# A change to a kernel

A Trainium2 kernel in Tile for eight cores. Each change is traced through the code before it is run; then its result is given, and at the end why.

## The reference

~~~python
import numpy as np
import jax
import jax.numpy as jnp
def _softmax(x, axis=-1):
    return jax.nn.softmax(x, axis=axis)
def _gelu(x):
    return jax.nn.gelu(x, approximate=True)
def _silu(x):
    return jax.nn.silu(x)
def _sigmoid(x):
    return jax.nn.sigmoid(x)
def _layernorm(x, axis=-1, eps=1e-05):
    m = jnp.mean(x, axis=axis, keepdims=True)
    v = jnp.var(x, axis=axis, keepdims=True)
    return (x - m) / jnp.sqrt(v + eps)
def _scatter_add(tgt, idx, src, axis=0):
    return tgt.at[idx].add(src)
def _segment_sum(src, seg, n):
    return jax.ops.segment_sum(src, seg, n)
kernel_name = 'mk_flamingo_gated_d1_seqx_r4_a6f72b'
def setup_float32(seed: int=0):
    np.random.seed(seed)
    _w = jnp.asarray
    def _rec_inputs():
        import jax
        import jax.numpy as jnp
        _rk = jax.random.key(0)
        x = -7.109e-05 + 0.9999 * jax.random.normal(jax.random.fold_in(_rk, 1), (4, 512, 512), jnp.float32)
        _lenS = 512 - jax.random.randint(jax.random.fold_in(_rk, 7), (4,), 0, max(1, 512 // 4) + 1, jnp.int32)
        _lenS2 = 512 - jax.random.randint(jax.random.fold_in(_rk, 8), (4,), 0, max(1, 512 // 4) + 1, jnp.int32)
        _ctx_512P = jax.random.normal(jax.random.fold_in(_rk, 11), (4, 16, 128), jnp.float32)
        _ctx_512c = jax.random.dirichlet(jax.random.fold_in(_rk, 511), 0.3 * jnp.ones((16,), jnp.float32), (4, 512))
        _ctx_512t = jnp.einsum('bsk,bkd->bsd', _ctx_512c, _ctx_512P)
        _ctx_512t = _ctx_512t * jax.lax.rsqrt(jnp.mean(jnp.square(_ctx_512t)) + 1e-12) * 0.953939
        ctx_512 = 2.81802e-05 + 1.00001 * (_ctx_512t + 0.3 * jax.random.normal(jax.random.fold_in(_rk, 611), (4, 512, 128), jnp.float32))
        _g = jax.random.normal(jax.random.fold_in(_rk, 9001), (2, 1), jnp.float32)
        _g = jnp.sign(_g) * jnp.maximum(jnp.abs(_g), 1.0) + (_g == 0) * 1.0
        g_xattn = _g[0]
        g_ffn = _g[1]
        return (x, ctx_512, g_xattn, g_ffn)
    x, ctx_512, g_xattn, g_ffn = _rec_inputs()
    def _L0_xattn_setup():
        import jax, jax.numpy as jnp
        import numpy as np
        EPS = 1e-06
        IMAGE_DIMS = 512
        key = jax.random.key(0)
        k1, k2, k3 = jax.random.split(key, 3)
        B, I, J, D = (16, 512, 512, 128)
        p = jax.random.normal(k1, (B, I, J), dtype=jnp.float32)
        k_v = jax.random.normal(k2, (B, J, D), dtype=jnp.float32)
        W_k = jax.random.normal(k3, (D, D), dtype=jnp.float32) * (1.0 / np.sqrt(D))
        b_k = jnp.zeros((D,), dtype=jnp.float32)
        ln_gamma = jnp.ones((J,), dtype=jnp.float32)
        ln_beta = jnp.zeros((J,), dtype=jnp.float32)
        return {'p': p, 'k_v': k_v, 'W_k': W_k, 'b_k': b_k, 'ln_gamma': ln_gamma, 'ln_beta': ln_beta}
    _L0_xattn_all = _L0_xattn_setup()
    _L0_xattn_in = {k: v for k, v in _L0_xattn_all.items() if k in ('W_k', 'b_k', 'ln_gamma', 'ln_beta')}
    del _L0_xattn_all
    def _L0_ffn_setup():
        import jax, jax.numpy as jnp
        import numpy as np
        B, S, H = (2, 256, 512)
        E, K, F = (8, 2, 352)
        N_SHARED = 2
        FS = F * N_SHARED
        ROUTED_SCALE = 1.0
        def _swiglu_mlp(x, wg, wu, wd):
            return jax.nn.silu(x @ wg.T) * (x @ wu.T) @ wd.T
        key = jax.random.key(0)
        ks = jax.random.split(key, 8)
        def w(k, shape, fan_in):
            return jax.random.normal(k, shape, jnp.float32) * (1.0 / np.sqrt(fan_in))
        return {'hidden_states': jax.random.normal(ks[0], (B, S, H), jnp.float32), 'gate_weight': w(ks[1], (E, H), H), 'w_gate': w(ks[2], (E, F, H), H), 'w_up': w(ks[3], (E, F, H), H), 'w_down': w(ks[4], (E, H, F), F), 'sw_gate': w(ks[5], (FS, H), H), 'sw_up': w(ks[6], (FS, H), H), 'sw_down': w(ks[7], (H, FS), FS)}
    _L0_ffn_all = _L0_ffn_setup()
    _L0_ffn_in = {k: v for k, v in _L0_ffn_all.items() if k in ('gate_weight', 'w_gate', 'w_up', 'w_down', 'sw_gate', 'sw_up', 'sw_down')}
    del _L0_ffn_all
    return {'x': x, 'ctx_512': ctx_512, 'g_xattn': g_xattn, 'g_ffn': g_ffn, 'L0_xattn_W_k': _L0_xattn_in['W_k'], 'L0_xattn_b_k': _L0_xattn_in['b_k'], 'L0_xattn_ln_gamma': _L0_xattn_in['ln_gamma'], 'L0_xattn_ln_beta': _L0_xattn_in['ln_beta'], 'L0_ffn_gate_weight': _L0_ffn_in['gate_weight'], 'L0_ffn_w_gate': _L0_ffn_in['w_gate'], 'L0_ffn_w_up': _L0_ffn_in['w_up'], 'L0_ffn_w_down': _L0_ffn_in['w_down'], 'L0_ffn_sw_gate': _L0_ffn_in['sw_gate'], 'L0_ffn_sw_up': _L0_ffn_in['sw_up'], 'L0_ffn_sw_down': _L0_ffn_in['sw_down']}
def reference_float32(x, ctx_512, g_xattn, g_ffn, L0_xattn_W_k, L0_xattn_b_k, L0_xattn_ln_gamma, L0_xattn_ln_beta, L0_ffn_gate_weight, L0_ffn_w_gate, L0_ffn_w_up, L0_ffn_w_down, L0_ffn_sw_gate, L0_ffn_sw_up, L0_ffn_sw_down):
    import jax
    import jax.numpy as jnp
    def _L0_xattn_ref(p, k_v, W_k, b_k, ln_gamma, ln_beta):
        import jax, jax.numpy as jnp
        import numpy as np
        EPS = 1e-06
        IMAGE_DIMS = 512
        kv = k_v @ W_k.T + b_k
        out = jnp.einsum('bij,bjd->bid', p, kv)
        scale = IMAGE_DIMS ** (-0.5)
        sim = jnp.einsum('bid,bjd->bij', out, kv) * scale
        mu = jnp.mean(sim, axis=-1, keepdims=True)
        var = jnp.var(sim, axis=-1, keepdims=True)
        sim = (sim - mu) * jax.lax.rsqrt(var + EPS) * ln_gamma + ln_beta
        attn = jax.nn.softmax(sim, axis=-1)
        return attn
    def _L0_ffn_ref(hidden_states, gate_weight, w_gate, w_up, w_down, sw_gate, sw_up, sw_down):
        import jax, jax.numpy as jnp
        import numpy as np
        B, S, H = (2, 256, 512)
        E, K, F = (8, 2, 352)
        N_SHARED = 2
        FS = F * N_SHARED
        ROUTED_SCALE = 1.0
        def _swiglu_mlp(x, wg, wu, wd):
            return jax.nn.silu(x @ wg.T) * (x @ wu.T) @ wd.T
        b, s, h = hidden_states.shape
        x = hidden_states.reshape(-1, h)
        T = x.shape[0]
        logits = x.astype(jnp.float32) @ gate_weight.astype(jnp.float32).T
        scores = jax.nn.softmax(logits, axis=-1)
        topk_w, topk_idx = jax.lax.top_k(scores, K)
        topk_w = topk_w / (jnp.sum(topk_w, axis=-1, keepdims=True) + 1e-20)
        topk_w = topk_w * ROUTED_SCALE
        cw = jnp.zeros((T, E), jnp.float32).at[jnp.arange(T)[:, None], topk_idx].add(topk_w)
        g = jax.nn.silu(jnp.einsum('th,efh->tef', x, w_gate)) * jnp.einsum('th,efh->tef', x, w_up)
        expert_out = jnp.einsum('tef,ehf->teh', g, w_down)
        y = jnp.einsum('te,teh->th', cw, expert_out).reshape(b, s, h)
        y = y + _swiglu_mlp(x, sw_gate, sw_up, sw_down).reshape(b, s, h)
        return y
    x = x + jnp.tanh(g_xattn[0]) * _L0_xattn_ref(_layernorm(x, axis=-1), ctx_512, L0_xattn_W_k, L0_xattn_b_k, L0_xattn_ln_gamma, L0_xattn_ln_beta)
    x = x + jnp.tanh(g_ffn[0]) * _L0_ffn_ref(_layernorm(x, axis=-1), L0_ffn_gate_weight, L0_ffn_w_gate, L0_ffn_w_up, L0_ffn_w_down, L0_ffn_sw_gate, L0_ffn_sw_up, L0_ffn_sw_down)
    return x
_drawn_inputs = setup_float32
def setup_float32(seed=0):
    import zlib
    import numpy as np
    out = dict(_drawn_inputs(seed))
    spreads = {'L0_xattn_b_k': (0.0, 2.0),
     'L0_xattn_ln_gamma': (1.0, 0.6),
     'L0_xattn_ln_beta': (0.0, 2.0)}
    factors = {'ctx_512': 3.975, 'L0_xattn_W_k': 8.0}
    for name, (base, spread) in spreads.items():
        noise = np.random.default_rng([zlib.crc32(name.encode()), seed]).standard_normal(out[name].shape)
        drawn = base * np.exp(spread * noise) if base else spread * noise
        out[name] = jnp.asarray(drawn.astype(out[name].dtype))
    for name, factor in factors.items():
        out[name] = (out[name] * factor).astype(out[name].dtype)
    return out
def setup_inputs():
    return {k: jnp.asarray(v).astype(jnp.bfloat16) for k, v in setup_float32(0).items()}
def reference(**inputs):
    out = reference_float32(**{k: v.astype(jnp.float32) for k, v in inputs.items()})
    return jax.tree.map(lambda v: v.astype(jnp.bfloat16), out)
~~~

## The kernel

This version passes the check below.

~~~python
from concourse import bass, mybir
from concourse.libnrt import (
    PhysicalAddress,
    get_dma_mask_from_physical,
    logical_to_physical_core_id,
)
F32 = mybir.dt.float32
BF = mybir.dt.bfloat16
I32 = mybir.dt.int32
ALU = mybir.AluOpType
ACTF = mybir.ActivationFunctionType
AX = mybir.AxisListType
C8 = ("core_a", "core_b", "hbm")
E, CAP = 8, 128
ROUND = 128
FT = (128, 128, 96)
S512 = 512 ** -0.5
def input_shard_spec():
    return {
        "x": (("core_a", "core_b"), "hbm", None),
        "ctx_512": (("core_a", "core_b"), None, None),
        "L0_ffn_w_gate": (C8, None, None),
        "L0_ffn_w_up": (C8, None, None),
        "L0_ffn_w_down": (C8, None, None),
        "L0_ffn_sw_gate": ("hbm", ("core_a", "core_b")),
        "L0_ffn_sw_up": ("hbm", ("core_a", "core_b")),
        "L0_ffn_sw_down": (("core_a", "core_b"), "hbm"),
    }
def flat(ap):
    n = len(ap.shape) - 1
    names = " ".join("abcd"[:n])
    return ap.rearrange(f"p {names} -> p ({names})") if n > 1 else ap
def flat8(ap):
    n = len(ap.shape) - 2
    names = " ".join("abcd"[:n])
    return ap.rearrange(f"p r {names} -> p r ({names})") if n > 1 else ap
def kernel(tc, ins, outs):
    with tc.sbuf_pool(name="sb", bufs=1) as sb, tc.psum_pool(name="pm", bufs=1) as pmm, tc.manual_schedule():
        body(tc, ins, outs[0], sb, pmm)
def body(tc, ins, out, sb, pmm):
    nc = tc.nc
    V, S, G, PE, SP = nc.vector, nc.scalar, nc.gpsimd, nc.tensor, nc.sync
    def tile(shape, dt, name):
        return sb.tile(shape, dt, name=name)
    mm = [pmm.tile([128, 512], F32, name=f"mm{i}") for i in range(5)]
    tw = pmm.tile([128, 512], F32, name="tw")
    acc = [pmm.tile([128, 512], F32, name=f"acc{i}") for i in range(2)]
    turn = [0]
    def bank():
        turn[0] += 1
        return mm[turn[0] % 5]
    def bf(t):
        return t[:].bitcast(BF)
    x_sb = tile([128, 2, 512], BF, "x_sb")
    ctx_sb = tile([128, 4, 128], BF, "ctx_sb")
    w_sb = tile([128, 128], BF, "w_sb")
    gb = tile([1, 2, 512], BF, "gb")
    gx = tile([128, 2], BF, "gx")
    gw_sb = tile([8, 512], BF, "gw_sb")
    sg_sb = tile([88, 4, 128], BF, "sg_sb")
    su_sb = tile([88, 4, 128], BF, "su_sb")
    sd_sb = tile([128, 352], BF, "sd_sb")
    wg_sb = tile([128, 3, 512], BF, "wg_sb")
    wu_sb = tile([128, 3, 512], BF, "wu_sb")
    wd_sb = tile([128, 4, 352], BF, "wd_sb")
    SP.dma_start(out=ctx_sb[:], in_=ins["ctx_512"][0].rearrange("(p m) c -> p m c", m=4))
    SP.dma_start(out=x_sb[:], in_=ins["x"][0].rearrange("(i p) h -> p i h", p=128))
    SP.dma_start(out=sg_sb[:], in_=ins["L0_ffn_sw_gate"].rearrange("(p m) h -> p m h", m=4))
    SP.dma_start(out=su_sb[:], in_=ins["L0_ffn_sw_up"].rearrange("(p m) h -> p m h", m=4))
    SP.dma_start(out=gb[:, 0, :], in_=ins["L0_xattn_ln_gamma"][:].unsqueeze(0))
    SP.dma_start(out=gb[:, 1, :], in_=ins["L0_xattn_ln_beta"][:].unsqueeze(0))
    SP.dma_start(out=sd_sb[:], in_=ins["L0_ffn_sw_down"][:, :])
    for m in range(3):
        for dst, nm in ((wg_sb, "L0_ffn_w_gate"), (wu_sb, "L0_ffn_w_up")):
            SP.dma_start(out=dst[0:FT[m], m, :], in_=ins[nm][0, 128 * m:128 * m + FT[m], :])
    SP.dma_start(out=wd_sb[:], in_=ins["L0_ffn_w_down"][0].rearrange("(c p) f -> p c f", p=128))
    ident = tile([128, 128], BF, "ident")
    onesm = tile([128, 128], BF, "onesm")
    ones1 = tile([128, 128], BF, "ones1")
    neg1 = tile([1, 128], BF, "neg1")
    nhalf = tile([128, 1], F32, "nhalf")
    phalf = tile([128, 1], F32, "phalf")
    warm = tile([128, 1], F32, "warm")
    nonem = tile([128, 1], BF, "nonem")
    utri = tile([128, 128], BF, "utri")
    iota = tile([128, 512], F32, "iota")
    iotab = tile([128, CAP], BF, "iotab")
    iotah = tile([128, 512], mybir.dt.float16, "iotah")
    gT = tile([128, 3, E * CAP], BF, "gT")
    yT = tile([128, 4, 512 + CAP], BF, "yT")
    xs = tile([128, 4, E * CAP], BF, "xs")
    mS = tile([128, 2, 352], BF, "mS")
    mSD = tile([128, 384], BF, "mSD")
    sb_su = tile([128, 3, 256], BF, "su")
    mG = [tile([128, 4, 2, fm], BF, f"mG{m}") for m, fm in enumerate(FT)]
    mD = [tile([128, 384], BF, f"mD{h}") for h in range(4)]
    aS = tile([128, 8, 2, 352], BF, "aS")
    aSD = tile([128, 8, 3, 128], BF, "aSD")
    aGt = [tile([128, 64 * fm + 128 - fm], BF, f"aG{m}") for m, fm in enumerate(FT)]
    aG = [t[:, 0:64 * fm].rearrange("p (r f) -> p r f", r=8) for t, fm in zip(aGt, FT)]
    aD = [tile([128, 8, 3, 128], BF, f"aD{h}") for h in range(4)]
    o_sb = tile([128, 4, 256], BF, "o_sb")
    o_all = tile([128, 4, 8, 256], BF, "o_all")
    V.memset(ident[:], 0.0)
    V.memset(nhalf[:], -0.5)
    V.memset(phalf[:], 0.5)
    V.memset(onesm[:], 1.0 / 512)
    V.memset(nonem[:], -1.0 / 512)
    V.memset(ones1[:], 1.0)
    V.memset(neg1[:], -1.0)
    V.memset(acc[0][96:128, 128:192], 0.0)
    V.memset(aGt[2][:, 64 * 96:], 0.0)
    for n in (3, 4, 1):
        V.memset(mm[n][:], 0.0)
    S.activation(warm[:], nhalf[:], ACTF.Exp)
    for n in (2, 0):
        S.activation(mm[n][:], nhalf[:, 0:1].to_broadcast([128, 512]), ACTF.Copy, scale=0.0)
    G.affine_select(out=ident[:], in_=ident[:], compare_op=ALU.not_equal, fill=1.0, base=0,
                    pattern=[[-1, 128]], channel_multiplier=1)
    G.dma_start(out=w_sb[:], in_=ins["L0_xattn_W_k"][:, :])
    G.dma_start(out=gx[:, 0:1], in_=ins["g_xattn"][:].unsqueeze(0).to_broadcast([128, 1]))
    G.dma_start(out=gx[:, 1:2], in_=ins["g_ffn"][:].unsqueeze(0).to_broadcast([128, 1]))
    G.dma_start(out=gw_sb[:], in_=ins["L0_ffn_gate_weight"][:, :])
    pieces = [(flat(mS[:]), flat8(aS[:]))] + [(flat(mG[m][:]), aG[m]) for m in range(3)] + \
        [(mD[h][:], flat8(aD[h][:])) for h in range(2)] + [(mSD[:], flat8(aSD[:]))] + \
        [(mD[h][:], flat8(aD[h][:])) for h in range(2, 4)]
    with tc.collective(replica_groups=[list(range(8))], shared_outs=[a for _, a in pieces] + [o_all[:]],
                       sems=len(pieces) + 6) as cc:
        def gather(n):
            m_, a_ = pieces[n]
            inc = cc.remote_dma_broadcast_einops(a_, m_, remote_sem=cc.sems[n], repeat="R p f -> S p R f")
            cc.wait_inc(cc.sems[n], inc, acquire=[a_])
        for _ in range(17):
            PE.matmul(acc[1][:, 0:128], onesm[:], ones1[:], start=True, stop=True)
        xT = tile([128, 4, 256], BF, "xT")
        p_x = [bf(bank()), bf(bank())]
        xv = x_sb[:].rearrange("p i (q m) -> p i m q", m=4)
        def x_T(u):
            for m in range(2):
                for i in range(2):
                    PE.transpose(p_x[u][:, m * 256 + i * 128:m * 256 + i * 128 + 128], xv[:, i, 2 * u + m, :], ident[:])
            S.copy(xT[:, 2 * u:2 * u + 2, :].rearrange("p a b -> p (a b)"), p_x[u][:, 0:512])
        p_mean = bank()
        for m in range(4):
            PE.matmul(p_mean[:, 128:129], ctx_sb[:, m, :], nonem[:], start=(m == 0), stop=(m == 3))
        for m in range(4):
            PE.matmul(p_mean[:, 0:128], onesm[:], ctx_sb[:, m, :], start=(m == 0), stop=(m == 3))
        cmean = tile([128, 129], F32, "cmean")
        V.tensor_copy(cmean[:], p_mean[:, 0:129])
        p_c = bf(bank())
        for m in range(4):
            PE.transpose(p_c[:, m * 128:(m + 1) * 128], ctx_sb[:, m, :], ident[:])
        ctxcT = tile([128, 512], BF, "ctxcT")
        S.activation(ctxcT[:].rearrange("c (p m) -> c m p", m=4), p_c[:, 0:512].rearrange("c (m p) -> c m p", m=4),
                     ACTF.Identity, bias=cmean[:, 128:129])
        ctxc = tile([128, 4, 128], BF, "ctxc")
        V.tensor_tensor(ctxc[:], ctx_sb[:], cmean[:, 0:128].unsqueeze(1).to_broadcast([128, 4, 128]), ALU.subtract)
        x_T(0)
        p_a = bank()
        PE.matmul(p_a[:, 0:128], w_sb[:], w_sb[:], start=True, stop=True)
        a_sb = tile([128, 128], BF, "a_sb")
        V.tensor_copy(a_sb[:], p_a[:, 0:128])
        st = [tile([128, 6], F32, f"st{i}") for i in range(2)]
        mv = [tile([128, 2], F32, f"mv{i}") for i in range(2)]
        epsb = [tile([128, 1], F32, f"epsb{i}") for i in range(2)]
        m2 = [tile([128, 1], F32, f"m2{i}") for i in range(2)]
        nb = [tile([128, 1], F32, f"nb{i}") for i in range(2)]
        V.bn_stats(st[0][:], x_sb[:, 0, :])
        x_T(1)
        p_u, p_ac = mm[0], acc[0]
        PE.matmul(p_ac[:], a_sb[:], ctxcT[:], start=True, stop=True)
        acT = tile([128, 512], BF, "acT")
        V.tensor_copy(acT[:], p_ac[:])
        ngam, nbet = tile([128, 512], BF, "ngam"), mm[2]
        PE.matmul(mm[1][:], neg1[:], gb[:, 0, :], start=True, stop=True)
        S.copy(ngam[:], mm[1][:])
        for m in range(4):
            PE.matmul(p_u[:, 0:256], ctxc[:, m, :], xT[:, m, :], start=(m == 0), stop=(m == 3))
        uT = tile([128, 256], BF, "uT")
        V.tensor_copy(uT[:], p_u[:, 0:256])
        p = bf(tw)
        for q, t in enumerate((sg_sb, su_sb)):
            for m in range(4):
                o = q * 352 + m * 88
                PE.transpose(p[:, o:o + 88], t[:, m, :], ident[0:88, 0:88])
        S.copy(mS[:].rearrange("c q (p m) -> c q m p", m=4), p[:, 0:704].rearrange("c (q m p) -> c q m p", q=2, m=4))
        gather(0)
        PE.matmul(nbet[:], neg1[:], gb[:, 1, :], start=True, stop=True)
        acTg = tile([128, 512], BF, "acTg")
        V.tensor_tensor(acTg[:], p_ac[:], ngam[:], ALU.mult)
        tg = tile([128, 2], F32, "tg")
        S.activation(tg[:], gx[:], ACTF.Tanh)
        tgx, tgf = tg[:, 0:1], tg[:, 1:2]
        def stats(i):
            V.bn_aggr(mv[i][:], st[i][:])
            V.tensor_scalar(epsb[i][:], mv[i][:, 1:2], 1e-5, 512e-6, ALU.add, ALU.mult)
        stats(0)
        V.bn_stats(st[1][:], x_sb[:, 1, :])
        stats(1)
        def gate_up_T(m, t):
            fm = FT[m]
            p = bf(t)
            for k in range(4):
                for q, w in enumerate((wg_sb, wu_sb)):
                    o = (k * 2 + q) * fm
                    PE.transpose(p[:, o:o + fm], w[0:fm, m, k * 128:(k + 1) * 128], ident[0:fm, 0:fm])
            return flat(mG[m][:]), p[:, 0:8 * fm]
        def down_T(src, dst, t, o):
            p = bf(t)
            for m, fm in enumerate(FT):
                PE.transpose(p[0:fm, o + m * 128:o + (m + 1) * 128], src[:, 128 * m:128 * m + fm], ident[:])
            return dst[:], p[:, o:o + 384]
        p_s = [mm[3], mm[4]]
        p_g = [mm[1], mm[0]]
        p_w = mm[3]
        turn[0] = 0
        def spin(n, t=p_w):
            for _ in range(n):
                PE.matmul(t[:], a_sb[:], acT[:], start=True, stop=True)
        for t, w in ((p_s, acT), (p_g, acTg)):
            for i in range(2):
                PE.matmul(t[i][:], uT[:, i * 128:(i + 1) * 128], w[:], start=True, stop=True)
        dG = [gate_up_T(m, (acc[1], tw, acc[0])[m]) for m in range(3)]
        zt = [tile([128, 512], F32, f"zt{i}") for i in range(2)]
        ssq = [tile([128, 1], F32, f"ssq{i}") for i in range(2)]
        sd = [tile([128, 1], F32, f"sd{i}") for i in range(2)]
        r = [tile([128, 1], F32, f"r{i}") for i in range(2)]
        for i in range(2):
            S.activation(xs[:, i, 0:512], p_s[i][:], ACTF.Square, scale=S512, accum_out=ssq[i][:])
        for i in range(2):
            G.tensor_tensor(ssq[i][:], ssq[i][:], epsb[i][:], ALU.add)
            G.tensor_tensor(sd[i][:], ssq[i][:], phalf[:], ALU.pow)
            S.activation(zt[i][:], nbet[:], ACTF.Identity, scale=sd[i][:])
        V.tensor_copy(dG[0][0][:, 0:512], dG[0][1][:, 0:512])
        V.reciprocal(r[0][:], sd[0][:])
        V.tensor_copy(dG[0][0][:, 512:1024], dG[0][1][:, 512:1024])
        gather(1)
        G.affine_select(out=utri[:], in_=ones1[:], compare_op=ALU.is_gt, fill=0.0, base=0,
                        pattern=[[1, 128]], channel_multiplier=-1)
        G.iota(iota[:], pattern=[[1, 512]], base=0, channel_multiplier=0, allow_small_or_imprecise_dtypes=True)
        G.tensor_scalar_add(iotab[:], iota[:, 0:CAP], 1.0)
        G.tensor_copy(iotah[:], iota[:])
        ex = [tile([128, 512], F32, f"ex{i}") for i in range(2)]
        x2 = tile([128, 2, 512], F32, "x2")
        xhi = tile([128, 2, 512], BF, "xhi")
        xlo = tile([128, 2, 512], BF, "xlo")
        xhT = tile([128, 4, 256], BF, "xhT")
        xlT = tile([128, 4, 256], BF, "xlT")
        nmx = [tile([128, 1], F32, f"mx{i}") for i in range(2)]
        sm = [tile([128, 1], F32, f"sm{i}") for i in range(2)]
        rs = [tile([128, 1], F32, f"rs{i}") for i in range(2)]
        var = [tile([128, 1], F32, f"var{i}") for i in range(2)]
        r2 = [tile([128, 1], F32, f"r2{i}") for i in range(2)]
        nm = [tile([128, 1], F32, f"nm{i}") for i in range(2)]
        def top(i):
            V.tensor_tensor_reduce(zt[i][:], p_g[i][:], zt[i][:], r[i][:], 3.0e38, ALU.add, ALU.min, nmx[i][:])
            S.activation(ex[i][:], zt[i][:], ACTF.Exp, scale=-1.0, bias=nmx[i][:], accum_out=sm[i][:])
        def ratio(i):
            V.reciprocal(rs[i][:], sm[i][:])
            V.tensor_mul(rs[i][:], rs[i][:], tgx)
        def residual(i):
            V.scalar_tensor_tensor(x2[:, i, :], ex[i][:], rs[i][:], x_sb[:, i, :], ALU.mult, ALU.add)
        def square(i):
            S.activation(xs[:, 2 + i, 0:512], x2[:, i, :], ACTF.Square, scale=S512, bias=nb[i][:], accum_out=var[i][:])
        def rstd(i):
            G.tensor_scalar(r2[i][:], var[i][:], 1e-5, None, ALU.add)
            G.tensor_tensor(r2[i][:], r2[i][:], nhalf[:], ALU.pow)
        def norm(i):
            V.tensor_scalar(xhi[:, i, :], x2[:, i, :], m2[i][:], r2[i][:], ALU.subtract, ALU.mult)
        def norm32(i):
            S.activation(ex[i][:], x2[:, i, :], ACTF.Identity, scale=r2[i][:], bias=nm[i][:])
        def shift(i):
            V.scalar_tensor_tensor(nm[i][:], m2[i][:], -1.0, r2[i][:], ALU.mult, ALU.mult)
        p_h = [bf(bank()), bf(bank())]
        def xhi_T(i):
            for k in range(4):
                PE.transpose(p_h[i][:, k * 128:(k + 1) * 128], xhi[:, i, k * 128:(k + 1) * 128], ident[:])
        def xh_evac(i):
            V.tensor_copy(xhT[:, :, i * 128:(i + 1) * 128],
                          p_h[i][:, 0:512].rearrange("p (k t) -> p k t", k=4))
        def part(d, a, b):
            S.copy(d[0][:, a:b], d[1][:, a:b])
        dD = [down_T(wd_sb[:, h, :], mD[h], acc[1], 384 * h) for h in range(2)]
        spin(4)
        top(0)
        V.reciprocal(r[1][:], sd[1][:])
        top(1)
        for i in range(2):
            V.scalar_tensor_tensor(m2[i][:], tgx, 1.0 / 512, mv[i][:, 0:1], ALU.mult, ALU.add)
        for i in range(2):
            V.tensor_scalar(nb[i][:], m2[i][:], -S512, None, ALU.mult)
        dSD = down_T(sd_sb, mSD, mm[2], 512)
        part(dG[1], 0, 512)
        ratio(0)
        residual(0)
        square(0)
        spin(8)
        ratio(1)
        residual(1)
        square(1)
        V.tensor_copy(dG[1][0][:, 512:1024], dG[1][1][:, 512:1024])
        dD += [down_T(wd_sb[:, 2 + h, :], mD[2 + h], tw, 384 * h) for h in range(2)]
        gwT = tile([128, 4, 8], BF, "gwT")
        p_gw = bf(tw)[:, 1024 - 32:1024]
        for k in range(4):
            PE.transpose(p_gw[:, k * 8:(k + 1) * 8], gw_sb[:, k * 128:(k + 1) * 128], ident[0:8, 0:8])
        rstd(0)
        rstd(1)
        gather(2)
        shift(0)
        norm(0)
        spin(1)
        xhi_T(0)
        norm32(0)
        S.copy(*dSD)
        xh_evac(0)
        shift(1)
        norm(1)
        norm32(1)
        S.activation(warm[:], var[1][:], ACTF.Silu)
        G.memset(gT[96:128, 2, :], 0.0)
        for h in range(4):
            G.memset(yT[:, h, :], 0.0)
        gs = tile([128, 6, 256], BF, "gs")
        aSDv = aSD[:].rearrange("p (c s) t h -> p s t c h", s=2)
        sl = [tile([128, 512], BF, f"sl{i}") for i in range(4)]
        nsl = [0]
        su = sb_su
        def silu(pg, rows):
            nsl[0] = (nsl[0] + 1) % 4
            o = sl[nsl[0]][0:rows, 0:pg.shape[1]]
            S.activation(o, pg[0:rows, :], ACTF.Silu)
            return o
        def shared(ft, i, between=None):
            n = FT[ft]
            b = bank()
            for q in range(2):
                if q and between:
                    between()
                for half in range(2):
                    o = q * 256 + half * 128
                    for k in range(4):
                        PE.matmul(b[0:n, o:o + 128], aS[:, 2 * k + half, q, ft * 128:ft * 128 + n],
                                  xhT[:, k, i * 128:(i + 1) * 128], start=(k == 0), stop=(k == 3))
            s_ = silu(b[:, 0:256], n)
            o = gs[0:n, 2 * ft:2 * ft + 2, i * 128:(i + 1) * 128]
            u = b[0:n, 256:512]
            eng = V
            if i == 1:
                S.copy(su[0:n, ft, :], u)
                u, eng = su[0:n, ft, :], G
            return lambda: eng.tensor_tensor(o, s_.rearrange("p (a b) -> p a b", a=2),
                                             u.rearrange("p (a b) -> p a b", a=2), ALU.mult)
        p_l = bf(bank())
        def xlo_T(i):
            for k in range(4):
                PE.transpose(p_l[:, i * 512 + k * 128:i * 512 + (k + 1) * 128], xlo[:, i, k * 128:(k + 1) * 128],
                             ident[:])
        def low(i):
            V.tensor_tensor(xlo[:, i, :], ex[i][:], xhi[:, i, :], ALU.subtract)
        mul00 = shared(0, 0)
        low(0)
        xhi_T(1)
        xlo_T(0)
        low(1)
        xh_evac(1)
        xlo_T(1)
        V.tensor_copy(xlT[:].rearrange("p k (i t) -> p i k t", i=2), p_l.rearrange("p (i k t) -> p i k t", i=2, k=4))
        V.tensor_copy(flat(gwT[:]), p_gw)
        mul10 = shared(1, 0)
        mul00()
        S.copy(*dG[2])
        gather(3)
        p_lg = acc[1][:, 400:416]
        for i in range(2):
            for n, src in enumerate((xhT, xlT)):
                for k in range(4):
                    PE.matmul(p_lg[:, i * 8:i * 8 + 8], src[:, k, i * 128:(i + 1) * 128], gwT[:, k, :],
                              start=(n == 0 and k == 0), stop=(n == 1 and k == 3))
        mul20 = shared(2, 0)
        lg = tile([128, 2, 8], F32, "lg")
        V.tensor_copy(flat(lg[:]), p_lg)
        m8 = tile([128, 2, 8], F32, "m8")
        i8 = tile([128, 2, 8], mybir.dt.uint32, "i8")
        for i in range(2):
            V.max(out=m8[:, i, :], in_=lg[:, i, :])
        for i in range(2):
            V.max_index(out=i8[:, i, :], in_max=m8[:, i, :], in_values=lg[:, i, :])
        els = tile([128, 2, 2, 2, 8], F32, "els")
        es = els[:, 0]
        iota8 = iota[:, 0:8].unsqueeze(1).unsqueeze(1).to_broadcast([128, 2, 2, 8])
        pick = i8[:, :, 0:2].rearrange("p i s -> p s i").unsqueeze(3).to_broadcast([128, 2, 2, 8])
        for q, op in enumerate((ALU.is_equal, ALU.is_gt)):
            V.tensor_tensor(els[:, q], iota8, pick, op)
        mx2 = tile([128, 2, 2, 8], BF, "mx2")
        V.tensor_tensor(mx2[:].rearrange("p i q e -> p q i e"), els[:, :, 0], els[:, :, 1], ALU.add)
        dd = tile([128, 2, 8], F32, "dd")
        V.tensor_tensor(dd[:], m8[:], m8[:, :, 0:1].to_broadcast([128, 2, 8]), ALU.subtract)
        th = tile([128, 2, 8], F32, "th")
        S.activation(flat(th[:]), flat(dd[:]), ACTF.Tanh, scale=0.5)
        mul10()
        p_pos = acc[1][:, 416:448]
        def positions():
            PE.matmul(p_pos[:, 0:8], utri[:], mx2[:, 0, 0, :], start=True, stop=True)
            PE.matmul(p_pos[:, 8:16], ones1[:], mx2[:, 0, 0, :], start=True, stop=False)
            PE.matmul(p_pos[:, 8:16], utri[:], mx2[:, 1, 0, :], start=False, stop=True)
            for i in range(2):
                PE.matmul(p_pos[:, 16:32], ones1[:], mx2[:, i].rearrange("p a b -> p (a b)"),
                          start=(i == 0), stop=(i == 1))
        mul01 = shared(0, 1, positions)
        mul11 = shared(1, 1)
        P = tile([128, 2, 8, CAP], BF, "P")
        pc = p_pos[:, 0:16].rearrange("p (i e) -> p i e", i=2)
        pmb = tile([128, 2, 8], BF, "pmb")
        V.scalar_tensor_tensor(pmb[:], pc, 1.0, mx2[:, :, 0, :], ALU.add, ALU.mult)
        pmf = tile([128, 8], F32, "pmf")
        V.scalar_tensor_tensor(pmf[:], pc[:, 1, :], 1.0, mx2[:, 1, 0, :], ALU.add, ALU.mult)
        tab = tile([1, 24], I32, "tab")
        V.tensor_scalar(tab[:, 0:8], p_pos[0:1, 16:24], 1.0, float(ROUND), ALU.max, ALU.min)
        S.copy(*dD[0])
        S.copy(*dD[1])
        for i, hf in ((0, 0), (1, 0), (0, 1)):
            V.tensor_tensor(P[:, i, 4 * hf:4 * hf + 4], iotab[:].unsqueeze(1).to_broadcast([128, 4, CAP]),
                            pmb[:, i, 4 * hf:4 * hf + 4].unsqueeze(2).to_broadcast([128, 4, CAP]), ALU.is_equal)
        for e in range(4, 8):
            G.tensor_scalar(P[:, 1, e, :], iotab[:], pmf[:, e:e + 1], None, ALU.is_equal)
        pos = tile([128, 32], F32, "pos")
        over = tile([1, 1], F32, "over")
        pv = pos[:, 0:16].rearrange("p (i e) -> p i e", i=2)
        el = tile([128, 2, 8], F32, "el")
        hm = tile([128, 2, 8], F32, "hm")
        mul20()
        gather(4)
        gather(5)
        mul01()
        mul11()
        _, cnts = nc.values_load_multi_w_load_instructions(
            tab[0:1, 0:8], engines=[mybir.EngineType.PE], min_val=1, max_val=ROUND,
            skip_runtime_bounds_check_because="the table is clamped to this range where it is written")
        srs = [PE.shape_register(e) for e in range(8)]
        for e0, e1 in ((0, 3), (3, 6), (6, 8)):
            PE.move_shape(srs[e0:e1], [[(1, cnts[e])] for e in range(e0, e1)])
        for hf in range(2):
            if hf:
                mul21 = shared(2, 1)
                mul21()
                gather(6)
            for k in range(4):
                p_d = bank()
                for ee in range(4):
                    e = 4 * hf + ee
                    for i in range(2):
                        PE.matmul(p_d[:, ee * CAP:(ee + 1) * CAP].shape_from_register(srs[e]),
                                  xhi[:, i, k * 128:(k + 1) * 128], P[:, i, e, :].shape_from_register(srs[e]),
                                  start=(i == 0), stop=(i == 1), skip_group_check=True)
                (S.copy, V.tensor_copy)[k % 2](xs[:, k, hf * 512:(hf + 1) * 512], p_d[:])
        V.tensor_copy(tab[:, 8:16], p_pos[0:1, 24:32])
        V.tensor_copy(pos[:], p_pos)
        V.tensor_reduce(over[:], p_pos[0:1, 16:24], AX.X, ALU.max)
        V.tensor_scalar(tab[:, 16:17], over[:], float(ROUND), None, ALU.is_gt)
        V.tensor_scalar(hm[:], th[:], -1.0, 1.0, ALU.mult, ALU.add)
        V.tensor_scalar_add(el[:], th[:], 1.0)
        V.reciprocal(hm[:], hm[:])
        def gate_up(m, hf, by_pool=False):
            fm = FT[m]
            pg, pu = bank(), bank()
            for q, dst in enumerate((pg, pu)):
                for ee in range(4):
                    e = 4 * hf + ee
                    for k in range(4):
                        w0 = ((e * 4 + k) * 2 + q) * fm
                        PE.matmul(dst[:, ee * CAP:(ee + 1) * CAP].shape_from_register(srs[e]),
                                  aGt[m][:, w0:w0 + 128],
                                  xs[:, k, e * CAP:(e + 1) * CAP].shape_from_register(srs[e]),
                                  start=(k == 0), stop=(k == 3), skip_group_check=True)
            s_ = silu(pg, fm)
            o = gT[0:fm, m, hf * 512:(hf + 1) * 512]
            if by_pool:
                u = sb_su[0:fm, 0:2, :].rearrange("p a b -> p (a b)")
                S.copy(u, pu[0:fm, :])
                G.tensor_tensor(o, s_[0:fm, :], u, ALU.mult)
            else:
                V.tensor_tensor(o, s_[0:fm, :], pu[0:fm, :], ALU.mult)
        Wm = tile([128, 2, 512], BF, "Wm")
        wab = [zt[i // 2][:].bitcast(BF)[:, 512 * (i % 2):512 * (i % 2) + 512] for i in range(4)]
        def weigh(i):
            for s in range(2):
                V.tensor_scalar(wab[2 * i + s], iotah[:], gp[:, s, i:i + 1], wm[:, s, i:i + 1],
                                        ALU.is_equal, ALU.mult)
        def weigh_add(i):
            G.tensor_add(Wm[:, i, :], wab[2 * i], wab[2 * i + 1])
        pm2 = tile([128, 2, 8], BF, "pm2")
        wt = tile([128, 2, 2, 8], F32, "wt")
        def second_round(ba, bb):
            bas = xlT[:, :, 0:128]
            gas = xlT[:, 0:3, 128:256]
            P2 = P[:, :, 0, :]
            V.tensor_scalar_add(pm2[:], pmb[:], -float(ROUND))
            V.tensor_tensor(wt[:].rearrange("p s i e -> p (s i) e"), es[:].rearrange("p s i e -> p (s i) e"),
                            wv[:].rearrange("p s i -> p (s i)").unsqueeze(2).to_broadcast([128, 4, 8]), ALU.mult)
            V.tensor_tensor(wt[:, 0], wt[:, 0], wt[:, 1], ALU.add)
            with tc.For_i(0, 8, 1) as e:
                V.tensor_tensor(P2, iotab[:].unsqueeze(1).to_broadcast([128, 2, CAP]),
                                pm2[:, :, bass.ds(e, 1)].to_broadcast([128, 2, CAP]), ALU.is_equal)
                for k in range(4):
                    for i in range(2):
                        PE.matmul(ba[:, k * CAP:(k + 1) * CAP], xhi[:, i, k * 128:(k + 1) * 128], P2[:, i, :],
                                  start=(i == 0), stop=(i == 1), skip_group_check=True)
                V.tensor_copy(bas, ba[:].rearrange("p (k n) -> p k n", k=4))
                for m, fm in enumerate(FT):
                    for q, t in enumerate((ba, bb)):
                        for k in range(4):
                            PE.matmul(t[0:fm, m * CAP:(m + 1) * CAP],
                                      aGt[m][:, bass.ds(e * (8 * fm) + (k * 2 + q) * fm, fm)], bas[:, k, :],
                                      start=(k == 0), stop=(k == 3), skip_group_check=True)
                for r, c0, c1 in ((128, 0, 2), (96, 2, 3)):
                    S.activation(sl[0][0:r, c0 * CAP:c1 * CAP], ba[0:r, c0 * CAP:c1 * CAP], ACTF.Silu)
                    V.tensor_tensor(gas[0:r, c0:c1, :],
                                    sl[0][0:r, c0 * CAP:c1 * CAP].rearrange("p (m n) -> p m n", n=CAP),
                                    bb[0:r, c0 * CAP:c1 * CAP].rearrange("p (m n) -> p m n", n=CAP), ALU.mult)
                for h in range(4):
                    for m, fm in enumerate(FT):
                        PE.matmul(ba[:, h * 128:(h + 1) * 128], gas[0:fm, m, :],
                                  aD[h][0:fm, bass.ds(e, 1), m, :], start=(m == 0), stop=(m == 2),
                                  skip_group_check=True)
                V.tensor_copy(xlo[:, 0, :], ba[:])
                V.tensor_tensor(P2, P2, wt[:, 0, :, bass.ds(e, 1)].to_broadcast([128, 2, CAP]), ALU.mult)
                for i in range(2):
                    PE.transpose(bf(bb)[:, i * 128:(i + 1) * 128], P2[:, i, :], ident[:])
                V.tensor_copy(xlo[:, 1, 0:256], bf(bb)[:, 0:256])
                for i, t in enumerate((ba, bb)):
                    PE.matmul(t[:], xlo[:, 1, i * 128:(i + 1) * 128], xlo[:, 0, :], start=True, stop=True)
                    V.scalar_tensor_tensor(x2[:, i, :], t[:], tgf, x2[:, i, :], ALU.mult, ALU.add)
        y = tile([128, 4, 512], BF, "y")
        WT = tile([128, 4, 256], BF, "WT")
        def down(h, hf):
            p_y = bank()
            for ee in range(4):
                e = 4 * hf + ee
                for m in range(3):
                    PE.matmul(p_y[:, ee * CAP:(ee + 1) * CAP].shape_from_register(srs[e]),
                              aD[h][:, e, m, :],
                              gT[:, m, e * CAP:(e + 1) * CAP].shape_from_register(srs[e]),
                              start=(m == 0), stop=(m == 2), skip_group_check=True)
            return p_y
        def pack(h, hf, p_y, ees=range(4)):
            for ee in ees:
                e = 4 * hf + ee
                (V.tensor_copy, S.copy)[h % 2](yT[:, h, bass.ds(offs[h % 2][e], CAP)],
                                               p_y[:, ee * CAP:(ee + 1) * CAP])
        def unpack(h):
            p = bf(tw if h == 2 else bank())[:, 0:512]
            for s in range(4):
                PE.transpose(p[:, s * 128:(s + 1) * 128], yT[:, h, s * 128:(s + 1) * 128], ident[:])
            (V.tensor_copy, S.copy)[h % 2](y[:, :, h * 128:(h + 1) * 128], p.rearrange("p (s t) -> p s t", s=4))
        def combine(h):
            for i in range(2):
                for s in range(4):
                    PE.matmul(acc[i][:, h * 128:(h + 1) * 128], WT[:, s, i * 128:(i + 1) * 128],
                              y[:, s, h * 128:(h + 1) * 128], start=False, stop=(s == 3), skip_group_check=True)
        def finish(c):
            for i in range(2):
                V.scalar_tensor_tensor(o_sb[:, 2 * c + i, :], acc[i][:, c * 256:(c + 1) * 256], tgf,
                                       x2[:, i, c * 256:(c + 1) * 256], ALU.mult, ALU.add)
        def shared_down(c, rows=(0, 1)):
            for i in rows:
                for t in range(6):
                    n = FT[t // 2]
                    PE.matmul(acc[i][:, c * 256:(c + 1) * 256], gs[0:n, t, i * 128:(i + 1) * 128],
                              aSDv[0:n, t % 2, t // 2, 2 * c:2 * c + 2], start=(t == 0), stop=False,
                              skip_group_check=True)
        z8 = tile([128, 2], F32, "z8")
        den = tile([128, 2], F32, "den")
        wv = tile([128, 2, 2], F32, "wv")
        t1 = tile([128, 2, 2, 8], F32, "t1")
        t2 = tile([128, 2, 2, 8], F32, "t2")
        lp = tile([128, 2, 2], F32, "lp")
        op = tile([128, 2, 2], F32, "op")
        gp = tile([128, 2, 2], F32, "gp")
        wm = tile([128, 2, 2], F32, "wm")
        gate_up(0, 0)
        V.tensor_mul(el[:], el[:], hm[:])
        V.tensor_tensor(t1[:, 0], es[:, 0], pv, ALU.mult)
        V.tensor_reduce(z8[:], el[:], AX.X, ALU.add)
        V.tensor_tensor(t1[:, 1], es[:, 1], pv, ALU.mult)
        V.scalar_tensor_tensor(den[:], z8[:], 1e-20, el[:, :, 1], ALU.mult, ALU.add)
        V.tensor_tensor(t2[:].rearrange("p a b e -> p (a b) e"), es[:].rearrange("p a b e -> p (a b) e"),
                        pos[:, 24:32].unsqueeze(1).to_broadcast([128, 4, 8]), ALU.mult)
        gate_up(1, 0, True)
        S.copy(*dD[2])
        S.copy(*dD[3])
        gather(7)
        V.tensor_scalar_add(den[:], den[:], 1.0)
        V.tensor_reduce(lp[:], t1[:], AX.X, ALU.add)
        V.reciprocal(wv[:, 0, :], den[:])
        V.tensor_reduce(op[:], t2[:], AX.X, ALU.add)
        V.tensor_mul(wv[:, 1, :], wv[:, 0, :], el[:, :, 1])
        V.tensor_add(gp[:], lp[:], op[:])
        V.scalar_tensor_tensor(wm[:], lp[:], float(ROUND), wv[:], ALU.is_lt, ALU.mult)
        weigh(0)
        gate_up(0, 1)
        weigh(1)
        weigh_add(0)
        gate_up(1, 1, True)
        weigh_add(1)
        gather(8)
        _, flag = nc.values_load_multi_w_load_instructions(
            tab[0:1, 16:17], min_val=0, max_val=1, skip_runtime_bounds_check_because="the result of a comparison")
        offs = []
        for eng in (mybir.EngineType.DVE, mybir.EngineType.Activation):
            _, o = nc.values_load_multi_w_load_instructions(
                tab[0:1, 8:16], engines=[eng], min_val=0, max_val=512,
                skip_runtime_bounds_check_because="prefix sums of at most 512 assignments")
            offs.append(o)
        gate_up(2, 0)
        gate_up(2, 1)
        p00 = down(0, 0)
        p10 = down(1, 0)
        p01 = down(0, 1)
        p11 = down(1, 1)
        p_wt = bf(tw)
        for s in range(4):
            for i in range(2):
                PE.transpose(p_wt[:, s * 256 + i * 128:s * 256 + (i + 1) * 128], Wm[:, i, s * 128:(s + 1) * 128],
                             ident[:])
        pack(0, 0, p00)
        pack(1, 0, p10)
        pack(0, 1, p01)
        pack(1, 1, p11)
        V.tensor_copy(flat(WT[:]), p_wt)
        with tc.If(flag[0] != 0, preferred_fallthrough_block=False):
            second_round(mm[(turn[0] + 1) % 5], tw)
        shared_down(0, (0,))
        unpack(0)
        shared_down(0, (1,))
        unpack(1)
        p20 = down(2, 0)
        p21 = down(2, 1)
        pack(2, 0, p20)
        combine(0)
        p30 = down(3, 0)
        p31 = down(3, 1)
        combine(1)
        finish(0)
        pack(2, 1, p21)
        pack(3, 0, p30)
        pack(3, 1, p31)
        shared_down(1)
        unpack(2)
        unpack(3)
        combine(2)
        combine(3)
        finish(1)
        ov = out[:, :, :].rearrange("b (q i p) (c h) -> p c i (b q) h", q=2, i=2, p=128, c=2)
        whole, lo, hi = slice(0, 128), slice(0, 64), slice(64, 128)
        parts = [(0, whole), (1, whole), (2, lo), (2, hi), (3, lo), (3, hi)]
        for arm in tc.SwitchCoreId([mybir.EngineType.Pool, mybir.EngineType.SP]):
            me = arm.logical % 8
            here = int(arm) % 128
            phys = [logical_to_physical_core_id(arm.logical - me + k, arm.node_id_4 & 1, trn_type="TRN2")
                    for k in range(8)]
            to = PhysicalAddress.from_phys(phys[0], node_id=arm.node_id_4)
            for j, (n, r) in enumerate(parts):
                s = cc.sems[len(pieces) + j]
                if me:
                    cc.remote_dma(o_all[r, n, me], o_sb[r, n], remote_sem=s, pid=to.pnc, routing_id=to.rid,
                                  dma_engine_mask=get_dma_mask_from_physical(here, phys[0]))
                else:
                    if n % 2 == 0 and r.start == 0:
                        for i in range(2):
                            SP.dma_start(out=ov[:, n // 2, i, 0], in_=o_sb[:, n + i])
                    cc.wait_entry_barrier(synchronizes=[o_all[r, n]])
                    total = sum(bin(get_dma_mask_from_physical(phys[k], here)).count("1") for k in range(1, 8))
                    cc.wait_inc(s, total, acquire=[o_all[r, n, 1:8]])
                    SP.dma_start(out=ov[r, n // 2, n % 2, 1:8], in_=o_all[r, n, 1:8])
~~~

## The check

Each version is built for the chip and then run in the instruction-level simulator with its race detector on. The run must end, and the outputs must be finite and agree with the reference within bounds. A version can fail by a data race, a semaphore race, a deadlock, NaN or inf, wrong values, a read of memory that it has not written, or a refusal by the build. The simulator fills memory that was never written with NaN and refuses most reads of bytes that still belong to an earlier tile. Tile gives a tile its slot at its first write; tiles of one tag take their slots in the order in which the code first writes them, while other ready work may be reordered; a deadlock over slots is found when the kernel is built.

## Change 1, to the kernel above

~~~diff
--- before.py
+++ after.py
@@ -172,12 +172,6 @@
         acT = tile([128, 512], BF, "acT")
         V.tensor_copy(acT[:], p_ac[:])
         ngam, nbet = tile([128, 512], BF, "ngam"), mm[2]
-        PE.matmul(mm[1][:], neg1[:], gb[:, 0, :], start=True, stop=True)
-        S.copy(ngam[:], mm[1][:])
-        for m in range(4):
-            PE.matmul(p_u[:, 0:256], ctxc[:, m, :], xT[:, m, :], start=(m == 0), stop=(m == 3))
-        uT = tile([128, 256], BF, "uT")
-        V.tensor_copy(uT[:], p_u[:, 0:256])
         p = bf(tw)
         for q, t in enumerate((sg_sb, su_sb)):
             for m in range(4):
@@ -185,12 +179,14 @@
                 PE.transpose(p[:, o:o + 88], t[:, m, :], ident[0:88, 0:88])
         S.copy(mS[:].rearrange("c q (p m) -> c q m p", m=4), p[:, 0:704].rearrange("c (q m p) -> c q m p", q=2, m=4))
         gather(0)
-        PE.matmul(nbet[:], neg1[:], gb[:, 1, :], start=True, stop=True)
+        for m in range(4):
+            PE.matmul(p_u[:, 0:256], ctxc[:, m, :], xT[:, m, :], start=(m == 0), stop=(m == 3))
+        uT = tile([128, 256], BF, "uT")
+        V.tensor_copy(uT[:], p_u[:, 0:256])
+        PE.matmul(mm[1][:], neg1[:], gb[:, 0, :], start=True, stop=True)
+        S.copy(ngam[:], mm[1][:])
         acTg = tile([128, 512], BF, "acTg")
         V.tensor_tensor(acTg[:], p_ac[:], ngam[:], ALU.mult)
-        tg = tile([128, 2], F32, "tg")
-        S.activation(tg[:], gx[:], ACTF.Tanh)
-        tgx, tgf = tg[:, 0:1], tg[:, 1:2]
         def stats(i):
             V.bn_aggr(mv[i][:], st[i][:])
             V.tensor_scalar(epsb[i][:], mv[i][:, 1:2], 1e-5, 512e-6, ALU.add, ALU.mult)
@@ -220,6 +216,8 @@
         for t, w in ((p_s, acT), (p_g, acTg)):
             for i in range(2):
                 PE.matmul(t[i][:], uT[:, i * 128:(i + 1) * 128], w[:], start=True, stop=True)
+            if w is acT:
+                PE.matmul(nbet[:], neg1[:], gb[:, 1, :], start=True, stop=True)
         dG = [gate_up_T(m, (acc[1], tw, acc[0])[m]) for m in range(3)]
         zt = [tile([128, 512], F32, f"zt{i}") for i in range(2)]
         ssq = [tile([128, 1], F32, f"ssq{i}") for i in range(2)]
@@ -227,6 +225,9 @@
         r = [tile([128, 1], F32, f"r{i}") for i in range(2)]
         for i in range(2):
             S.activation(xs[:, i, 0:512], p_s[i][:], ACTF.Square, scale=S512, accum_out=ssq[i][:])
+        tg = tile([128, 2], F32, "tg")
+        S.activation(tg[:], gx[:], ACTF.Tanh)
+        tgx, tgf = tg[:, 0:1], tg[:, 1:2]
         for i in range(2):
             G.tensor_tensor(ssq[i][:], ssq[i][:], epsb[i][:], ALU.add)
             G.tensor_tensor(sd[i][:], ssq[i][:], phalf[:], ALU.pow)
@@ -235,6 +236,10 @@
         V.reciprocal(r[0][:], sd[0][:])
         V.tensor_copy(dG[0][0][:, 512:1024], dG[0][1][:, 512:1024])
         gather(1)
+        for i in range(2):
+            V.scalar_tensor_tensor(m2[i][:], tgx, 1.0 / 512, mv[i][:, 0:1], ALU.mult, ALU.add)
+        for i in range(2):
+            V.tensor_scalar(nb[i][:], m2[i][:], -S512, None, ALU.mult)
         G.affine_select(out=utri[:], in_=ones1[:], compare_op=ALU.is_gt, fill=0.0, base=0,
                         pattern=[[1, 128]], channel_multiplier=-1)
         G.iota(iota[:], pattern=[[1, 512]], base=0, channel_multiplier=0, allow_small_or_imprecise_dtypes=True)
@@ -278,19 +283,12 @@
         def xh_evac(i):
             V.tensor_copy(xhT[:, :, i * 128:(i + 1) * 128],
                           p_h[i][:, 0:512].rearrange("p (k t) -> p k t", k=4))
-        def part(d, a, b):
-            S.copy(d[0][:, a:b], d[1][:, a:b])
         dD = [down_T(wd_sb[:, h, :], mD[h], acc[1], 384 * h) for h in range(2)]
         spin(4)
         top(0)
         V.reciprocal(r[1][:], sd[1][:])
         top(1)
-        for i in range(2):
-            V.scalar_tensor_tensor(m2[i][:], tgx, 1.0 / 512, mv[i][:, 0:1], ALU.mult, ALU.add)
-        for i in range(2):
-            V.tensor_scalar(nb[i][:], m2[i][:], -S512, None, ALU.mult)
         dSD = down_T(sd_sb, mSD, mm[2], 512)
-        part(dG[1], 0, 512)
         ratio(0)
         residual(0)
         square(0)
@@ -298,7 +296,7 @@
         ratio(1)
         residual(1)
         square(1)
-        V.tensor_copy(dG[1][0][:, 512:1024], dG[1][1][:, 512:1024])
+        V.tensor_copy(*dG[1])
         dD += [down_T(wd_sb[:, 2 + h, :], mD[2 + h], tw, 384 * h) for h in range(2)]
         gwT = tile([128, 4, 8], BF, "gwT")
         p_gw = bf(tw)[:, 1024 - 32:1024]
@@ -309,7 +307,6 @@
         gather(2)
         shift(0)
         norm(0)
-        spin(1)
         xhi_T(0)
         norm32(0)
         S.copy(*dSD)
@@ -420,6 +417,8 @@
         S.copy(*dD[0])
         S.copy(*dD[1])
         for i, hf in ((0, 0), (1, 0), (0, 1)):
+            if hf:
+                mul20()
             V.tensor_tensor(P[:, i, 4 * hf:4 * hf + 4], iotab[:].unsqueeze(1).to_broadcast([128, 4, CAP]),
                             pmb[:, i, 4 * hf:4 * hf + 4].unsqueeze(2).to_broadcast([128, 4, CAP]), ALU.is_equal)
         for e in range(4, 8):
@@ -429,7 +428,6 @@
         pv = pos[:, 0:16].rearrange("p (i e) -> p i e", i=2)
         el = tile([128, 2, 8], F32, "el")
         hm = tile([128, 2, 8], F32, "hm")
-        mul20()
         gather(4)
         gather(5)
         mul01()
@@ -629,7 +627,7 @@
         pack(1, 1, p11)
         V.tensor_copy(flat(WT[:]), p_wt)
         with tc.If(flag[0] != 0, preferred_fallthrough_block=False):
-            second_round(mm[(turn[0] + 1) % 5], tw)
+            second_round(mm[(turn[0] + 4) % 5], tw)
         shared_down(0, (0,))
         unpack(0)
         shared_down(0, (1,))
@@ -637,16 +635,17 @@
         p20 = down(2, 0)
         p21 = down(2, 1)
         pack(2, 0, p20)
+        pack(2, 1, p21)
+        shared_down(1, (0,))
         combine(0)
         p30 = down(3, 0)
         p31 = down(3, 1)
+        pack(3, 0, p30)
+        pack(3, 1, p31)
+        shared_down(1, (1,))
+        unpack(2)
         combine(1)
         finish(0)
-        pack(2, 1, p21)
-        pack(3, 0, p30)
-        pack(3, 1, p31)
-        shared_down(1)
-        unpack(2)
         unpack(3)
         combine(2)
         combine(3)
~~~

### Trace

1. The hunks in order.
 - Hunks 1 and 2: the `ngam` and `p_u`/`uT` blocks move below `gather(0)` and swap order (mm[1], mm[0]). The `nbet` matmul (mm[2]) and `tg` leave this place.
 - Hunk 3: `nbet` is written between the `p_s` and `p_g` matmuls.
 - Hunk 4: `tg` is computed after the two Square activations.
 - Hunk 5: `m2` and `nb` are computed after `gather(1)`.
 - Hunks 6 and 7: `part` goes away; `dG[1]` (tw to mG[1]) is evacuated by one Vector copy.
 - Hunk 8: `spin(1)` (mm[3]) is removed.
 - Hunks 9 and 10: `mul20()` moves into the P loop.
 - Hunk 11: the scratch bank of `second_round` changes from turn+1 to turn+4.
 - Hunk 12: the tail is reordered. `shared_down(1)` is split into rows 0 and 1, which go before `combine(0)`'s successors and before `finish(0)`; `pack(2,1)`, `pack(3,*)` and `unpack(2)` move up. It touches acc[0], acc[1] and tw.

2. Banks at the start. `turn` runs 1, 2 for `p_x` (mm[1], mm[2]), 3 for `p_mean`, 4 for `p_c`, and 5, that is mm[0], for `p_a`. `p_u` is mm[0], and `a_sb` is copied out before it. mm[1] takes the gamma broadcast after `x_T(0)` has been copied to xT, and mm[2] takes beta after `x_T(1)` has been copied. The new order only delays these writes. `uT` is still written before the `p_s` matmuls, and `ngam` before `acTg`.

3. Does `p_g` clobber something still wanted? `p_g = [mm[1], mm[0]]` follows `S.copy(ngam[:], mm[1][:])` and `V.tensor_copy(uT[:], p_u[:, 0:256])` in program order, and Tile orders the accesses per bank. `nbet` is written in the first trip, when `w is acT`, before its only readers, `S.activation(zt[i][:], nbet[:], ...)`. `dSD` reuses mm[2] at columns 512:896 of the bf16 view later than those readers. This closes.

4. New position of `tg`: who reads `tgx` first? The first reader is now the `m2` line after `gather(1)`, which follows `S.activation(tg[:], gx[:], ACTF.Tanh)`. `mv[i]` comes from `stats(0)` and `stats(1)`, above. `nb` precedes `square(0)`, and `m2` precedes `shift` and `norm`. All names exist before use.

5. `V.tensor_copy(*dG[1])` expands to `flat(mG[1][:])`, [128, 1024], and `p[:, 0:1024]` of tw in bf16. It stands before `dD += [down_T(..., tw, ...)]`, which overwrites tw, and before `gather(2)`, which sends mG[1]. Vector may read PSUM at bf16. `part` has no other caller in the printed code.

6. `mul20()` runs in the third trip only, `(0, 1)`, so once. Its closure exists since `shared(2, 0)`. Its `sl` slot is 3; later silus take 0 (mul01) and 1 (mul11), so slot 3 is intact. Its bank is next reused by a later `bank()` call, which comes after this point in the program. No conflict arises.

7. `second_round(mm[(turn[0] + 4) % 5], tw)`: with T the turn after p11, p00, p10, p01, p11 hold T-3, T-2, T-1, T. T+4 is T-1 mod 5, the bank of p01. Is it live? `pack(0, 1, p01)` has already read it, and `p_wt` in tw was read by the WT copy. The bank is free under program order.

8. The rotating banks of the tail. After the If: unpack(0) T+1, unpack(1) T+2, p20 T+3, p21 T+4, p30 T+5, p31 T+6, unpack(3) T+7. p30 takes p11's old bank, and p31 takes unpack(0)'s, already copied to y. unpack(2) uses tw after the WT copy, and yT column block h=2 is fully packed by then (`pack(2, 0)`, `pack(2, 1)`). This holds.

9. Now the accumulators. `shared_down(c, rows)` issues `start=(t == 0)` into `acc[i][:, c * 256:(c + 1) * 256]`, and `combine(h)` issues `start=False` into `acc[i][:, h * 128:...]`, so it relies on written bits. The Trainium skill (PSUM) states that a matmul with the first flag clears the bits, not the data, over the whole 2 KiB bank in the quadrants written. acc[i] is [128, 512] fp32, one full bank, and the output spans all 128 partitions. So the second half's start clears the first half's bits too.

10. Old order: `shared_down(0)`, combine(0), combine(1), `finish(0)`, then `shared_down(1)`. The first half was read out before the bank's bits were cleared again, so nothing was lost.

11. New order for acc[0]:
 - `shared_down(0, (0,))`: t=0 clears the bank, and columns 0:256 hold the shared sum with bits set.
 - `shared_down(1, (0,))`: t=0 clears all 512 columns' bits and sets 256:512. Columns 0:256 keep their data with bits clear.
 - `combine(0)`, i=0, s=0: `start=False` into 0:128 meets clear bits and overwrites. The shared sum is lost; s=1..3 then accumulate onto the routed part alone.
 - `combine(1)`, i=0: the same in 128:256.

12. New order for acc[1]: `combine(0)`, i=1, runs before `shared_down(1, (1,))`, so 0:128 has the full sum in data. Then `shared_down(1, (1,))` clears the bits, and `combine(1)`, i=1, s=0 overwrites 128:256. Columns 0:128 are only read afterwards and stay right. The second half, 256:512, is right in both banks, since combine(2) and combine(3) find bits set after `shared_down(1)` and no start follows.

13. Could the order on the PE save it? Matmuls run in program order, and the skill's tensor page says MATMULs start and complete in order. Nothing sits between to re-set the bits, and `skip_group_check=True` removes an objection about overlapping groups. The loss therefore happens on every schedule.

14. Size. `finish(0)` writes `acc * tgf + x2`. The lost shared MLP has 704 features, with weights scaled by fan-in: silu times up has a spread near 0.6, and the output about the same. |tanh(g)| is at least 0.76 because |g| >= 1. So errors of about half a unit appear in three of the eight 128-token by 128-column blocks. The values remain finite: the overwritten data is real matmul output, and no uninitialised byte is read.

15. Other faults: semaphores and gathers keep their sources written before the send, and `gather(n)` order is unchanged. No race, deadlock or build objection was found in steps 2 to 8. The one fault met is the cleared bits of step 11, certain on every run. The forecast is finite outputs in which the shared expert's part is missing for a large share of columns 0:256.

Verdict before the run: it gives wrong values (chance of passing: 3 in 100).

### Result

The version gave wrong values.

~~~text
AssertionError: relative error 2.823576e-01 > 2e-2
assert 0.282357550636388 < 0.02
~~~

## Trying a fix

Steps 11 and 12 found it: the relative error 0.282 against the bound 2e-2 is the shared sum that `combine` overwrote in three blocks. Each bank needs one clearing start, in `shared_down(0)`; `shared_down(1)` then meets clear bits in columns 256:512 and overwrites unaided, so the new order stays.

~~~diff
--- before.py
+++ after.py
@@ -566,5 +566,5 @@
                     n = FT[t // 2]
                     PE.matmul(acc[i][:, c * 256:(c + 1) * 256], gs[0:n, t, i * 128:(i + 1) * 128],
-                              aSDv[0:n, t % 2, t // 2, 2 * c:2 * c + 2], start=(t == 0), stop=False,
+                              aSDv[0:n, t % 2, t // 2, 2 * c:2 * c + 2], start=(c == 0 and t == 0), stop=False,
                               skip_group_check=True)
         z8 = tile([128, 2], F32, "z8")
~~~

For each i the start of `shared_down(0)` clears all 512 columns, and only columns 0:256 are written before `shared_down(1)`, so its t=0 matmul overwrites the old `p_pos` data and t=1 to 5 add. The bits under 0:256 survive for `combine(0)` and `combine(1)`. The new risk is an objection to a group without a start; `combine` already uses that form. No second fault shows in the reordered banks. Chance of passing: 93 in 100.

The patched version passed the check.

The run confirms that one clearing start per bank is enough in the new order; the patched version was not run on a chip. The patch cures the fault and gives up no part of the change. The forecast's "overwrites the old `p_pos` data" for each i is false for i=0, and for i=1 it names only part of the old data: `p_pos` is `acc[1][:, 416:448]`. In `acc[0]`, columns 256:384 hold the `dG[2]` transposes and columns 384:512 hold older `p_ac` data. The code shows no other place to mend.

## Why change 1 failed

The rule is the PSUM page's in the Trainium skill: a matmul with the first flag clears the written bits, not the data, of the whole 2 KiB bank in the quadrants it writes, so disjoint columns give no protection. Before the change, `finish(0)` read columns 0:256 before `shared_down(1)` issued its start. The rule is measured on trn2, so a chip would give wrong sums without an error.

The trace in hindsight. The forecast was right. Steps 9 to 12 decided it and hold. Recounted against the code: T+4 is the bank of T-1 modulo 5, `mul20` uses `sl` slot 3, and the three lost blocks are two in `acc[0]` and one in `acc[1]`. Step 13's remark that `skip_group_check=True` removes an objection rests on the flag's name, a guess. Step 14's size is an estimate; the failing run gives one relative error and does not show which blocks were wrong. The patched version passed with only the start condition changed, which bears out the cause and agrees with step 15, which named no second fault.

To carry over. When a second accumulation group in the same PSUM bank is moved ahead of the first group's last accumulating matmul, check which matmul carries `start`: on trn2 it clears the written bits of the whole bank in the quadrants it writes, disjoint columns included.
